# Layer-norm moments spread across the ScalarE operand-splitting work, with their scratch output and the phase 2 and 4 row order rearranged

A Trainium2 kernel in raw Bass, reviewed for correctness before it was run.

## The reference

~~~python
import numpy as np
import jax
import jax.numpy as jnp
def _softmax(x, axis=-1):
    return jax.nn.softmax(x, axis=axis)
def _gelu(x):
    return jax.nn.gelu(x, approximate=True)
def _silu(x):
    return jax.nn.silu(x)
def _sigmoid(x):
    return jax.nn.sigmoid(x)
def _layernorm(x, axis=-1, eps=1e-05):
    m = jnp.mean(x, axis=axis, keepdims=True)
    v = jnp.var(x, axis=axis, keepdims=True)
    return (x - m) / jnp.sqrt(v + eps)
def _scatter_add(tgt, idx, src, axis=0):
    return tgt.at[idx].add(src)
def _segment_sum(src, seg, n):
    return jax.ops.segment_sum(src, seg, n)
kernel_name = 'mk_adj_resnorm_d2_adj_r2_33b544'
def setup_inputs(seed: int=0):
    np.random.seed(seed)
    _w = jnp.asarray
    def _rec_inputs():
        import jax
        import jax.numpy as jnp
        _gk = jax.random.key(seed)
        x = -0.000929 + 1 * jax.random.normal(jax.random.fold_in(_gk, 1), (8192, 128), jnp.float32)
        _a = jax.random.bernoulli(jax.random.fold_in(_gk, 2), 0.000244141, (8192, 8192))
        _a = jnp.logical_or(_a, jnp.swapaxes(_a, -1, -2))
        _a = jnp.logical_or(_a, jnp.eye(8192, dtype=bool))
        _af = _a.astype(jnp.float32)
        _af = _af * jax.random.uniform(jax.random.fold_in(_gk, 3), (8192, 8192), jnp.float32, 0.05, 1)
        adj = _af
        return (x, adj)
    x, adj = _rec_inputs()
    def _L0_gnn_setup():
        import jax, jax.numpy as jnp
        import numpy as np
        N = 4096
        IN_DIM = 128
        OUT_DIM = 128
        key = jax.random.key(seed)
        k1, k2, k3, k4 = jax.random.split(key, 4)
        X = jax.random.normal(k1, (N, IN_DIM), dtype=jnp.float32)
        A = jax.random.uniform(k2, (N, N), dtype=jnp.float32)
        limit = float(np.sqrt(6.0 / (IN_DIM + OUT_DIM)))
        W = jax.random.uniform(k3, (OUT_DIM, IN_DIM), dtype=jnp.float32, minval=-limit, maxval=limit)
        b = jnp.zeros((OUT_DIM,), dtype=jnp.float32)
        return {'X': X, 'A': A, 'W': W, 'b': b}
    _L0_gnn_all = _L0_gnn_setup()
    _L0_gnn_in = {k: v for k, v in _L0_gnn_all.items() if k in ('W', 'b')}
    del _L0_gnn_all
    def _L1_gnn_setup():
        import jax, jax.numpy as jnp
        import numpy as np
        N = 8192
        F_IN = 128
        F_OUT = 128
        K = 3
        key = jax.random.key(seed)
        k1, k2, k3 = jax.random.split(key, 3)
        x = jax.random.normal(k1, (N, F_IN), dtype=jnp.float32)
        L_tilde = jax.random.normal(k2, (N, N), dtype=jnp.float32) / jnp.sqrt(jnp.float32(N))
        weight = jax.random.normal(k3, (K, F_IN, F_OUT), dtype=jnp.float32) * (1.0 / np.sqrt(F_IN))
        bias = jnp.zeros((F_OUT,), dtype=jnp.float32)
        return {'x': x, 'L_tilde': L_tilde, 'weight': weight, 'bias': bias}
    _L1_gnn_all = _L1_gnn_setup()
    _L1_gnn_in = {k: v for k, v in _L1_gnn_all.items() if k in ('weight', 'bias')}
    del _L1_gnn_all
    return {'x': x, 'adj': adj, 'L0_gnn_W': _L0_gnn_in['W'], 'L0_gnn_b': _L0_gnn_in['b'], 'L1_gnn_weight': _L1_gnn_in['weight'], 'L1_gnn_bias': _L1_gnn_in['bias']}
def reference(x, adj, L0_gnn_W, L0_gnn_b, L1_gnn_weight, L1_gnn_bias):
    import jax
    import jax.numpy as jnp
    def _L0_gnn_ref(X, A, W, b):
        import jax, jax.numpy as jnp
        import numpy as np
        N = 4096
        IN_DIM = 128
        OUT_DIM = 128
        A_hat = A + jnp.eye(A.shape[0], dtype=A.dtype)
        degree = A_hat.sum(axis=1)
        d_inv_sqrt = degree ** (-0.5)
        d_inv_sqrt = jnp.where(jnp.isinf(d_inv_sqrt), 0.0, d_inv_sqrt)
        A_norm = d_inv_sqrt[:, None] * A_hat * d_inv_sqrt[None, :]
        h = A_norm @ X
        return h @ W.T + b
    def _L1_gnn_ref(x, L_tilde, weight, bias):
        import jax, jax.numpy as jnp
        import numpy as np
        N = 8192
        F_IN = 128
        F_OUT = 128
        K = 3
        T_prev = x
        T_curr = L_tilde @ x
        out = T_prev @ weight[0]
        if K > 1:
            out = out + T_curr @ weight[1]
        for k in range(2, K):
            T_next = 2.0 * (L_tilde @ T_curr) - T_prev
            out = out + T_next @ weight[k]
            T_prev, T_curr = (T_curr, T_next)
        return out + bias
    x = _layernorm(x + _L0_gnn_ref(x, adj, L0_gnn_W, L0_gnn_b), axis=-1)
    x = _layernorm(x + _L1_gnn_ref(x, adj, L1_gnn_weight, L1_gnn_bias), axis=-1)
    return x
_drawn_inputs = setup_inputs
def setup_inputs(seed=0):
    import zlib
    import numpy as np
    out = dict(_drawn_inputs(seed))
    spreads = {'L0_gnn_b': (0.0, 0.1), 'L1_gnn_bias': (0.0, 0.335)}
    factors = {}
    for name, (base, spread) in spreads.items():
        noise = np.random.default_rng([zlib.crc32(name.encode()), seed]).standard_normal(out[name].shape)
        drawn = base * np.exp(spread * noise) if base else spread * noise
        out[name] = jnp.asarray(drawn.astype(out[name].dtype))
    for name, factor in factors.items():
        out[name] = (out[name] * factor).astype(out[name].dtype)
    return out
~~~

## The kernel before

This version passed the check below.

Parts that the change does not touch are left out, as marked.

~~~python
from contextlib import ExitStack
import concourse.bass as bass
from concourse import mybir
ALU = mybir.AluOpType
ACT = mybir.ActivationFunctionType
AX_X = mybir.AxisListType.X
F32 = mybir.dt.float32
F32R = mybir.dt.float32r
BF16 = mybir.dt.bfloat16
P = 128
Q = 32
NQ = P // Q
BLK = 1024
HALF = 512
CH = BLK // P
COLS_Q = BLK // NQ
GR = HALF // Q
TILE = HALF * BLK // P
STRIPS = HALF // P
DMAS = 4
COLS_T = COLS_Q // 2
GC = 2
NG = CH // GC
GSZ = GC * HALF
LN_EPS = 1e-5
def tri(n):
    return n * (n + 1) // 2
def build(nc, x, adj, w0, b0, w1, b1, out):
    N, D = x.shape
    NB = N // BLK
    assert D == P and adj.shape[0] == N and NB >= 2 * STRIPS and NB % 2 == 0
    WITH = tri(NB)
    STRICT = tri(NB - 1)
    def q_1(i, j): return tri(i - 2) + (i - 1) + j
    def q_2(r, m): return STRICT + tri(r) + m
    def q_3(i, j): return STRICT + WITH + tri(i) + j
    def q_4(r, m): return STRICT + 2 * WITH + tri(r) + m
    def a_1(i, j): return q_1(i, j)
    def a_2(r, m): return STRICT + tri(r) + m
    def a_3(i, j): return STRICT + WITH + tri(i - 1) + j
    def a_4(r, m): return 2 * STRICT + WITH + tri(r) + m
    def b_2(r, m): return tri(r - 1) + m
    def b_3(i, j): return STRICT + tri(i) + j
    MID = NB // 2
    with ExitStack() as ctx:
        def sb(name, shape, dt=F32):
            return ctx.enter_context(nc.sbuf_tensor(name, shape, dt))
        def ps(name, shape):
            return ctx.enter_context(nc.psum_tensor(name, shape, F32))
        def sem(name):
            return ctx.enter_context(nc.semaphore(name))
# ... lines 52 to 146 left out
        DVE_CONST = 4 + NQ + NQ + 2
# ... lines 148 to 172 left out
        def _(sp):
# ... lines 174 to 177 left out
            def free(semaphore, count):
                if not isinstance(count, int) or count > 0:
                    alone(sp.wait_ge(semaphore, count))
            def tile(t, i, j, q):
                free(nat_free[t], q)
                for a in range(NQ):
                    src = adj[bass.ds(i * BLK, BLK), bass.ds(j * BLK + a * COLS_Q + t * COLS_T, COLS_T)]
                    dst = nat[t][Q * a:Q * a + Q, :].rearrange("r (g c) -> r g c", g=2 * GR)
                    sp.dma_start(dst, src.rearrange("(g r) c -> r g c", r=Q)).then_inc(tile_in[t], 16)
# ... lines 187 to 189 left out
            def strips(h, i, j, count):
                free(strips_free[h], count)
                for s in range(STRIPS):
                    src = adj[bass.ds(i * BLK + h * HALF + s * P, P), bass.ds(j * BLK, BLK)]
                    sp.dma_start(strip_of(h, s), src).then_inc(strips_in[h], 16)
            def row_1(i, more=None, strips_left=False):
                if more is None:
                    with sp.Fori(0, i) as m:
                        for t in range(2):
                            tile(t, i, m, q_1(i, m))
                            strips(t, i, NB - 1 - m, NB * i + m)
                    if strips_left:
                        with sp.Fori(0, NB - 2 * i) as e:
                            for h in range(2):
                                strips(h, i, i + e, NB * i + i + e)
                else:
                    with sp.Fori(0, more) as m:
                        square(i, m, q_1(i, m))
# ... lines 208 to 213 left out
            with sp.Fori(1, NB) as j:
                for h in range(2):
                    strips(h, 0, j, j)
            row_1(1, strips_left=True)
            with sp.Fori(2, MID) as i:
                row_1(i, strips_left=True)
            row_1(MID)
            with sp.Fori(0, NB - MID - 1) as k:
                row_1(MID + 1 + k, 2 * k + 2)
            with sp.Fori(0, NB) as r:
                with sp.Fori(0, r + 1) as m:
                    square(NB - 1 - r, NB - 1 - m, q_2(r, m))
            with sp.Fori(0, NB) as i:
                with sp.Fori(0, i + 1) as j:
                    square(i, j, q_3(i, j))
            with sp.Fori(0, NB) as r:
                with sp.Fori(0, r + 1) as m:
                    square(NB - 1 - r, NB - 1 - m, q_4(r, m))
        @block.gpsimd
        def _(pool):
            nc.gpsimd.memset(ident[:], 0.0).then_inc(pool_const, 1)
            nc.gpsimd.memset(neg_half[:], -0.5).then_inc(pool_const, 1)
            pool.wait_ge(pool_const, 2)
            nc.gpsimd.affine_select(out=ident[:], in_=ident[:], compare_op=ALU.not_equal, fill=1.0, base=0,
                                    pattern=[[-1, P]], channel_multiplier=1).then_inc(pool_const, 1)
            def load_x(i):
                for a in range(NQ):
                    dst = xrow[Q * a:Q * a + Q, :].rearrange("c (b d) -> c b d", b=CH)
                    pool.dma_start(dst, node_rows(x, i, a)).then_inc(xrow_in, 16)
            def power(dst, src, signal):
                nc.gpsimd.tensor_tensor(dst[:], src[:], neg_half[:], ALU.pow).then_inc(signal, 1)
            def low_group(q, h, g, first=False):
                pool.wait_ge(high_set, 2 * NG * q + NG * h + g + 1)
                if not (first and h == 0 and g < 2):
                    pool.wait_ge(used, 2 * NG * q + NG * h + g - 1)
                nc.gpsimd.tensor_tensor(low[g % 2][:], at[g][:], high[g][:].bitcast(F32), ALU.subtract).then_inc(low_pool, 1)
            def low_half(w_h, w_l, src, row, half, w_high, w_low, blocks):
                alone(pool.wait_ge(w_high, 2 * blocks + half + 1))
                part_ = slice(half * HALF, (half + 1) * HALF)
                nc.gpsimd.tensor_tensor(w_l[:, part_], halfof(src, row, half), w_h[:, part_].bitcast(F32),
                                        ALU.subtract).then_inc(w_low, 1)
            def low_block(q, row, a=None, b=None, first=False):
                for t in range(2):
                    if a is not None:
                        low_half(wa_h, wa_l, dx_t, row, t, wa_high, wa_low, a)
                    if b is not None:
                        low_half(wb_h, wb_l, x1, row, t, wb_high, wb_low, b)
                    low_group(q, t, 1, first)
                    low_group(q, t, 3)
            load_x(0)
            pool.wait_ge(safe_set, 1)
            power(root, safe, root_set)
            pool.wait_ge(dx_set, 1)
            load_x(1)
            low_block(0, 0, a=0, first=True)
            pool.wait_ge(safe_set, 2)
            power(root, safe, root_set)
            def row_1(i, more):
                alone(pool.wait_ge(dx_set, i))
                load_x(i)
                with pool.Fori(0, more if more is not None else i) as j:
                    low_block(q_1(i, j), j, a=a_1(i, j))
                if more is not None:
                    with pool.Fori(0, NB - i) as m:
                        low_block(q_1(i, more + m), i - 1 - m, a=a_1(i, more + m))
                pool.wait_ge(safe_set, i + 1)
                power(root, safe, root_set)
            with pool.Fori(2, MID + 1) as i:
                row_1(i, None)
            with pool.Fori(0, NB - MID - 1) as k:
                row_1(MID + 1 + k, 2 * k + 2)
            def power_norm(rows):
                pool.wait_ge(var_set, rows + 1)
                power(rstd, var, root_set)
                pool.wait_ge(root_set, NB + rows + 1)
                nc.gpsimd.tensor_tensor(shift[:], mean[:], rstd[:], ALU.mult).then_inc(rstd_set, 1)
            def bias_x(r):
                pool.wait_ge(xrow_in, 16 * NQ * (NB + r + 1))
                nc.gpsimd.tensor_tensor(per_chunk(xrow[:]), per_chunk(xrow[:]), over_chunks(bias0[:]),
                                        ALU.add).then_inc(xb_set, 1)
            pool.wait_ge(dx_set, NB)
            load_x(NB - 1)
            low_block(q_2(0, 0), NB - 1, a=a_2(0, 0))
            pool.wait_ge(const_in, 16 * 4)
            bias_x(0)
            power_norm(0)
            pool.wait_ge(z_set, 1)
            load_x(NB - 2)
            low_block(q_2(1, 0), NB - 1, a=a_2(1, 0), b=b_2(1, 0))
            low_block(q_2(1, 1), NB - 2, a=a_2(1, 1))
            bias_x(1)
            with pool.Fori(2, NB) as r:
                low_block(q_2(r, 0), NB - 1, a=a_2(r, 0), b=b_2(r, 0))
                power_norm(r - 1)
                alone(pool.wait_ge(z_set, r))
                load_x(NB - 1 - r)
                with pool.Fori(1, r) as m:
                    low_block(q_2(r, m), NB - 1 - m, a=a_2(r, m), b=b_2(r, m))
                low_block(q_2(r, r), NB - 1 - r, a=a_2(r, r))
                bias_x(r)
            power_norm(NB - 1)
            low_block(q_3(0, 0), 0, b=b_3(0, 0))
            low_block(q_3(1, 0), 0, a=a_3(1, 0), b=b_3(1, 0))
            low_block(q_3(1, 1), 1, b=b_3(1, 1))
            with pool.Fori(2, NB) as i:
                with pool.Fori(0, i) as j:
                    low_block(q_3(i, j), j, a=a_3(i, j), b=b_3(i, j))
                low_block(q_3(i, i), i, b=b_3(i, i))
            low_block(q_4(0, 0), NB - 1, a=a_4(0, 0))
            with pool.Fori(1, NB) as r:
                low_block(q_4(r, 0), NB - 1, a=a_4(r, 0))
                power_norm(NB + r - 1)
                with pool.Fori(1, r + 1) as m:
                    low_block(q_4(r, m), NB - 1 - m, a=a_4(r, m))
            power_norm(2 * NB - 1)
        @block.scalar
        def _(act):
            def copy(dst, src):
                return nc.scalar.activation(dst, src, ACT.Copy)
            def high_group(q, h, g, first=False):
                act.wait_ge(turned, 2 * NG * q + NG * h + g + 1)
                if h == 1 or not first:
                    act.wait_ge(used, 2 * NG * q + NG * (h - 1) + g + 1)
                copy(high[g][:], at[g][:]).then_inc(high_set, 1)
            def high_half(w_h, src, row, t, w_high, last):
                if last is not None:
                    act.wait_ge(used, 2 * NG * last + NG * (t + 1))
                part_ = slice(t * HALF, (t + 1) * HALF)
                copy(w_h[:, part_], halfof(src, row, t)).then_inc(w_high, 1)
            def high_block(q, row, a=None, b=None, first=False, between=None, beside=None):
                for t in range(2):
                    if a is not None:
                        high_half(wa_h, dx_t, row, t, wa_high, a if a is not False else None)
                    if b is not None:
                        high_half(wb_h, x1, row, t, wb_high, b if b is not False else None)
                    for g in range(NG):
                        high_group(q, t, g, first)
                        if beside is not None:
                            beside(t, g)
                        if (t, g) == (0, 1) and between is not None:
                            between(0)
                            between(1)
                    act.sem_inc(nat_free[t], 1)
            ups = up_sum[:].rearrange("p (s j) -> p s j", j=NB)
            def strip(h, s, j, count):
                if s == 0:
                    act.wait_ge(strips_in[h], 16 * DMAS * (count + 1))
                summed = nc.scalar.activation(strip_of(h, s), strip_of(h, s), ACT.Copy,
                                              accum_out=ups[:, STRIPS * h + s, bass.ds(j, 1)])
                if s == STRIPS - 1:
                    summed.then_inc(strips_free[h], 1)
            def strips(j, count):
                for h in range(2):
                    for s in range(STRIPS):
                        strip(h, s, j, count)
            def take_h(i, h):
                act.wait_ge(used, 2 * NG * q_1(i, i) - 1 + h)
                copy(halfof(part, i, h), acc_a[:, h]).then_inc(a_taken[h], 1)
            def row_1(i, more=None, strips_left=False):
                act.wait_ge(sums_set, i)
                copy(ups[:, :, bass.ds(i - 1, 1)], zero_s[:].unsqueeze(2)).then_inc(up_zeroed, 1)
                first = isinstance(i, int) and i == 1
                def block_1(place, j, beside=None):
                    q = q_1(i, place)
                    high_block(q, j, a=False if first else q - 1, first=first, beside=beside)
                def pair(m, place, j):
                    block_1(place, j, beside=lambda t, g: strip(t, g, NB - 1 - m, NB * i + m))
                if first:
                    act.wait_ge(dx_set, 1)
                    pair(0, 0, 0)
                elif more is None:
                    with act.Fori(0, i) as m:
                        act.wait_ge(dx_set, m + 1)
                        pair(m, m, m)
                else:
                    with act.Fori(0, more) as m:
                        block_1(m, m)
# ... lines 391 to 398 left out
                        act.sem_inc(strips_in[h], 16 * DMAS)
                        act.sem_inc(strips_free[h], 1)
                take_h(i, 0)
                take_h(i, 1)
            act.wait_ge(dve_const, DVE_CONST)
            with act.Fori(0, NB) as j:
                strips(j, j)
            row_1(1, strips_left=True)
            with act.Fori(2, MID) as i:
                row_1(i, strips_left=True)
            row_1(MID)
            with act.Fori(0, NB - MID - 1) as k:
                row_1(MID + 1 + k, 2 * k + 2)
            def features(t, b):
                return t[:, b * P:(b + 1) * P]
            def moments(rows):
                for b in range(CH):
                    summed = nc.scalar.activation(features(s1, b), features(z, b), ACT.Copy, accum_out=sums[:, b:b + 1])
                summed.then_inc(sum_set, 1)
                act.wait_ge(sum_set, rows + 1)
                nc.scalar.activation(mean[:], sums[:], ACT.Copy, scale=-1.0 / D).then_inc(mean_set, 1)
                act.wait_ge(mean_set, rows + 1)
                for b in range(CH):
                    summed = nc.scalar.activation(features(s1, b), features(z, b), ACT.Square, bias=mean[:, b:b + 1],
                                                  accum_out=squares[:, b:b + 1])
                summed.then_inc(square_set, 1)
                act.wait_ge(square_set, rows + 1)
                nc.scalar.activation(var[:], squares[:], ACT.Copy, scale=1.0 / D, bias=LN_EPS).then_inc(var_set, 1)
            def scale(rows, dst, signal):
                act.wait_ge(rstd_set, rows + 1)
                for b in range(CH):
                    scaled = nc.scalar.activation(dst(b), features(z, b), ACT.Identity, scale=rstd[:, b:b + 1],
                                                  bias=shift[:, b:b + 1])
                scaled.then_inc(signal, 1)
            def norm_0(r):
                act.wait_ge(z_set, r + 1)
                moments(r)
                scale(r, lambda b: x1[:, bass.ds((NB - 1 - r) * BLK + b * P, P)], x1_set)
            def take_b(r, h):
                act.wait_ge(p0_set, 2 * r + h + 1)
                copy(halfof(part, NB - 1 - r, h), acc_b[:, h]).then_inc(b_taken[h], 1)
            act.wait_ge(dx_set, NB)
            high_block(q_2(0, 0), NB - 1, a=q_2(0, 0) - 1)
            norm_0(0)
            act.wait_ge(x1_set, 1)
            high_block(q_2(1, 0), NB - 1, a=q_2(1, 0) - 1, b=False)
            high_block(q_2(1, 1), NB - 2, a=q_2(1, 1) - 1)
            with act.Fori(2, NB) as r:
                high_block(q_2(r, 0), NB - 1, a=q_2(r, 0) - 1, b=q_2(r, 0) - 2, between=lambda h: take_b(r - 1, h))
                norm_0(r - 1)
                with act.Fori(1, r) as m:
                    act.wait_ge(x1_set, m + 1)
                    high_block(q_2(r, m), NB - 1 - m, a=q_2(r, m) - 1, b=q_2(r, m) - 1)
                high_block(q_2(r, r), NB - 1 - r, a=q_2(r, r) - 1)
            take_b(NB - 1, 0)
            take_b(NB - 1, 1)
            norm_0(NB - 1)
            def take_t(i):
                act.wait_ge(t_ps, i + 1)
                copy(blockof(dx_t, i), s0[:]).then_inc(t_set, 1)
                act.wait_ge(t_set, i + 1)
            def take_u(i, h):
                act.wait_ge(p0_set, 2 * NB + 2 * i + h + 1)
                copy(halfof(part, i, h), acc_a[:, h]).then_inc(a_taken[h], 1)
            act.wait_ge(x1_set, NB)
            high_block(q_3(0, 0), 0, b=q_3(0, 0) - 2)
            take_t(0)
            high_block(q_3(1, 0), 0, a=q_3(1, 0) - 2, b=q_3(1, 0) - 1)
            high_block(q_3(1, 1), 1, b=q_3(1, 1) - 1)
            with act.Fori(2, NB) as i:
                high_block(q_3(i, 0), 0, a=q_3(i, 0) - 2, b=q_3(i, 0) - 1, between=lambda h: take_u(i - 1, h))
                take_t(i - 1)
                with act.Fori(1, i) as j:
                    high_block(q_3(i, j), j, a=q_3(i, j) - 1, b=q_3(i, j) - 1)
                high_block(q_3(i, i), i, b=q_3(i, i) - 1)
            take_u(NB - 1, 0)
            take_u(NB - 1, 1)
            take_t(NB - 1)
            def stage_rows(r):
                if not isinstance(r, int):
                    act.wait_ge(out_ps, r)
                copy(xrow[:], blockof(x1, NB - 1 - r)).then_inc(rows_set, 1)
                copy(trow[:], blockof(dx_t, NB - 1 - r)).then_inc(rows_set, 1)
            def take_rows(r):
                act.wait_ge(rows_ps, 2 * r + 1)
                copy(xrow[:], s0[:]).then_inc(p12_set, 1)
                act.wait_ge(rows_ps, 2 * r + 2)
                copy(trow[:], s1[:]).then_inc(p12_set, 1)
            def store(r):
                scale(NB + r, lambda b: features(z, b), y_set)
                act.wait_ge(y_set, r + 1)
                for a in range(NQ):
                    src = z[Q * a:Q * a + Q, :].rearrange("c (b d) -> c b d", b=CH)
                    act.dma_start(node_rows(out, NB - 1 - r, a), src).then_inc(y_out, 16)
            def moments_1(r):
                act.wait_ge(s0_read, NB + r + 1)
                moments(NB + r)
            act.wait_ge(z_set, NB)
            high_block(q_4(0, 0), NB - 1, a=q_4(0, 0) - 2)
            stage_rows(0)
            take_rows(0)
            with act.Fori(1, NB) as r:
                high_block(q_4(r, 0), NB - 1, a=q_4(r, 0) - 1)
                moments_1(r - 1)
                stage_rows(r)
                store(r - 1)
                with act.Fori(1, r + 1) as m:
                    high_block(q_4(r, m), NB - 1 - m, a=q_4(r, m) - 1)
                take_rows(r)
            moments_1(NB - 1)
            store(NB - 1)
            act.wait_ge(y_out, 16 * NQ * NB)
        @block.vector
        def _(dve):
            nc.vector.memset(zero_s[:], 0.0).then_inc(dve_const, 1)
            nc.vector.memset(zeros[:], 0.0).then_inc(dve_const, 1)
            nc.vector.memset(ones_r[:].bitcast(F32), 1.0).then_inc(dve_const, 1)
            nc.vector.memset(blockof(part, 0), 0.0).then_inc(dve_const, 1)
            for q in range(NQ):
                nc.vector.memset(same_q[q][:], 0.0).then_inc(dve_const, 1)
            dve.wait_ge(pool_const, 3)
            dve.wait_ge(dve_const, 4 + NQ)
            for q in range(NQ):
                rows = slice(Q * q, Q * q + Q)
                corner = ident[rows, Q * q:Q * q + Q].unsqueeze(1).broadcast_to([Q, NQ, Q])
                nc.vector.tensor_copy(same_q[q][rows, :].rearrange("p (a c) -> p a c", a=NQ), corner).then_inc(dve_const, 1)
            nc.vector.tensor_copy(ident_r[:], ident[:]).then_inc(dve_const, 1)
            dve.wait_ge(w0_turned, 1)
            nc.vector.tensor_copy(w0t[:], s1[:, 0:D]).then_inc(dve_const, 1)
            def own_order(signal, start):
                count = [0]
# ... lines 530 to 533 left out
                return step
            def turn(q, h, g, first=False):
                if h == 1 or not first:
                    if g % 2:
                        dve.wait_ge(low_pool, NG * q + NG // 2 * (h - 1) + g // 2 + 1)
                    else:
                        dve.wait_ge(low_dve, NG * q + NG // 2 * (h - 1) + g // 2 + 1)
                half, pair = g % 2, g // 2
                src = nat[h][:].rearrange("p (g b c) -> p g b c", g=2 * GR, b=CH // 2)
                src = src[:, GR * half:GR * (half + 1), GC * pair:GC * (pair + 1)]
                dst = at[g][:].rearrange("p (b g r) -> p g b r", b=GC, g=GR)
                nc.vector.transpose(dst, src).then_inc(turned, 1)
            def low_group(q, h, g, first=False):
                dve.wait_ge(high_set, 2 * NG * q + NG * h + g + 1)
                if not (first and h == 0 and g < 2):
                    dve.wait_ge(used, 2 * NG * q + NG * h + g - 1)
                nc.vector.tensor_tensor(low[g % 2][:], at[g][:], high[g][:].bitcast(F32), ALU.subtract).then_inc(low_dve, 1)
            def tile(q, h, first=False, between=None, late=None):
                dve.wait_ge(tile_in[h], 16 * DMAS * (q + 1))
                for g in range(0, NG, 2):
                    turn(q, h, g, first)
                    turn(q, h, g + 1, first)
                    if g == 0 and between is not None:
                        between(0)
                    if g > 0 and late is not None:
                        late()
                    low_group(q, h, g, first)
                    if g == 0 and between is not None:
                        between(1)
            def both(q, first=False, between=None, late=None):
                tile(q, 0, first, between)
                tile(q, 1, first, late=late)
            STEPS1 = NQ + 3
            def row_1(i):
                step = own_order(steps1, STEPS1 * i)
                lower = not isinstance(i, int) or i > 0
                if lower:
                    for h in range(2):
                        dve.wait_ge(used, 2 * NG * q_1(i, i) - 1 + h)
                        if not isinstance(i, int):
                            dve.wait_ge(deg_ps, i)
                        nc.vector.tensor_copy(packed(p0, h), in_order(acc_b[:, h])).then_inc(low_taken, 1)
                for h in range(2):
                    dve.wait_ge(strips_free[h], NB * i + NB)
# ... lines 578 to 581 left out
                for a in range(NQ):
                    rows = slice(Q * a, Q * a + Q)
                    step(nc.vector.tensor_scalar(deg[rows, :], s1[rows, CH * a:CH * a + CH], 1.0, None, ALU.add))
                if lower:
                    step(nc.vector.tensor_tensor(deg[:], deg[:], s1[:, 2 * GR:2 * GR + CH], ALU.add))
                else:
                    step(nc.vector.tensor_scalar(deg[:], deg[:], 0.0, None, ALU.add))
                step(nc.vector.tensor_scalar(is0[:], deg[:], 0.0, None, ALU.is_equal))
                nc.vector.tensor_tensor(safe[:], deg[:], is0[:], ALU.add).then_inc(safe_set, 1)
                dve.wait_ge(safe_set, i + 1)
                step(nc.vector.tensor_scalar(is0[:], is0[:], -1.0, 1.0, ALU.mult, ALU.add))
                dve.wait_ge(root_set, i + 1)
                d_i = dcol[:, bass.ds(i * CH, CH)]
                nc.vector.tensor_tensor(d_i, root[:], is0[:], ALU.mult).then_inc(d_set, 1)
                dve.wait_ge(d_set, i + 1)
                dve.wait_ge(xrow_in, 16 * NQ * (i + 1))
                nc.vector.tensor_tensor(per_chunk(blockof(dx_t, i)), per_chunk(xrow[:]), over_features(d_i),
                                        ALU.mult).then_inc(dx_set, 1)
            ups = up_sum[:].rearrange("p (s j) -> p s j", j=NB)
            row_1(0)
            both(0, first=True)
            row_1(1)
            with dve.Fori(2, NB) as i:
                with dve.Fori(0, i) as j:
                    both(q_1(i, j))
                row_1(i)
            def h_half(r, h):
                alone(dve.wait_ge(used, 2 * NG * q_2(r, r) + 2 * NG - 1 + h))
                nc.vector.tensor_tensor(packed(p0, h), in_order(acc_a[:, h]), in_order(halfof(part, NB - 1 - r, h)),
                                        ALU.add).then_inc(p0_set, 1)
            def z_0(r):
                i = NB - 1 - r
                dve.wait_ge(z_ps, r + 1)
                if not isinstance(r, int) or r > 0:
                    dve.wait_ge(x1_set, r)
                nc.vector.tensor_tensor(per_chunk(z[:]), per_chunk(s0[:]), over_features(dcol[:, bass.ds(i * CH, CH)]),
                                        ALU.mult).then_inc(s0_read, 1)
                dve.wait_ge(s0_read, r + 1)
                dve.wait_ge(xb_set, r + 1)
                nc.vector.tensor_tensor(z[:], z[:], xrow[:], ALU.add).then_inc(z_set, 1)
            for h in range(2):
                dve.wait_ge(a_taken[h], NB - 1)
            both(q_2(0, 0))
            h_half(0, 0)
            h_half(0, 1)
            dve.wait_ge(p0_set, 2)
            nc.vector.memset(blockof(part, NB - 1), 0.0).then_inc(part_zero, 1)
            z_0(0)
            both(q_2(1, 0))
            both(q_2(1, 1))
            with dve.Fori(2, NB) as r:
                both(q_2(r, 0), between=lambda h: h_half(r - 1, h), late=lambda: z_0(r - 1))
                with dve.Fori(1, r + 1) as m:
                    both(q_2(r, m))
            h_half(NB - 1, 0)
            h_half(NB - 1, 1)
            z_0(NB - 1)
            def t_half(i, h):
                if not isinstance(i, int) or i > 0:
                    dve.wait_ge(t_ps, i)
                alone(dve.wait_ge(used, 2 * NG * q_3(i, i) + 2 * NG - 1 + h))
                nc.vector.tensor_tensor(packed(p0, h), in_order(acc_b[:, h]), in_order(halfof(part, i, h)),
                                        ALU.add).then_inc(p0_set, 1)
            dve.wait_ge(part_zero, 1)
            for h in range(2):
                dve.wait_ge(b_taken[h], NB - 1)
            both(q_3(0, 0))
            t_half(0, 0)
            t_half(0, 1)
            dve.wait_ge(p0_set, 2 * NB + 2)
            nc.vector.memset(blockof(part, 0), 0.0).then_inc(part_zero, 1)
            both(q_3(1, 0))
            both(q_3(1, 1))
            with dve.Fori(2, NB) as i:
                both(q_3(i, 0), between=lambda h: t_half(i - 1, h))
                with dve.Fori(1, i + 1) as j:
                    both(q_3(i, j))
            t_half(NB - 1, 0)
            t_half(NB - 1, 1)
            def u_half(r, h):
                alone(dve.wait_ge(used, 2 * NG * q_4(r, r) + 2 * NG - 1 + h))
                nc.vector.tensor_tensor(packed(p0, h), in_order(acc_a[:, h]), in_order(halfof(part, NB - 1 - r, h)),
                                        ALU.add).then_inc(u_read, 1)
            def t2(r):
                dve.wait_ge(u_read, 2 * r + 2)
                dve.wait_ge(p12_set, 2 * r + 1)
                nc.vector.scalar_tensor_tensor(out=p0[:], in0=p0[:], scalar=2.0, in1=xrow[:], op0=ALU.mult,
                                               op1=ALU.subtract).then_inc(t2_set, 1)
            def z_1(r):
                dve.wait_ge(out_ps, r + 1)
                if isinstance(r, int) and r == 0:
                    dve.wait_ge(x1_set, NB)
                else:
                    dve.wait_ge(y_out, 16 * NQ * r)
                nc.vector.tensor_tensor(z[:], s0[:], blockof(x1, NB - 1 - r), ALU.add).then_inc(s0_read, 1)
            dve.wait_ge(t_ps, NB)
            dve.wait_ge(part_zero, 2)
            for h in range(2):
                dve.wait_ge(a_taken[h], 2 * NB - 2)
            both(q_4(0, 0))
            def row_4(r):
                tile(q_4(r, 0), 0, between=lambda h: u_half(r - 1, h))
                t2(r - 1)
                tile(q_4(r, 0), 1, late=lambda: z_1(r - 1))
                with dve.Fori(1, r + 1) as m:
                    both(q_4(r, m))
            row_4(1)
            with dve.Fori(2, NB) as r:
                row_4(r)
            u_half(NB - 1, 0)
            u_half(NB - 1, 1)
# ... lines 693 to 695 left out
        def _(pe):
            def chunk(t, b):
                return t[:, b * P:(b + 1) * P]
            def clear(acc, h):
                for b in range(HALF // P):
                    pe.matmul(acc[:, h, b * P:(b + 1) * P], zeros[:], zeros[:], start=(b == 0), stop=False,
                              skip_group_check=True)
            def add(to, w, m, stop=False):
                return pe.matmul(to, w, m, start=False, stop=stop, skip_group_check=True)
            def tile(q, t, a=None, b=None, sums=False, diagonal=False, opening=None):
                for g in range(NG):
                    h, pair = g % 2, g // 2
                    if g < 2 and opening is not None:
                        opening(h)
                    pe.wait_ge(high_set, 2 * NG * q + NG * t + g + 1)
                    products = [(acc_b, wb_h, wb_l, wb_low, b), (acc_a, wa_h, wa_l, wa_low, a)]
                    products = [p for p in products if p[-1] is not None]
                    for acc, w_h, w_l, w_low, blocks in products:
                        if g == 0:
                            pe.wait_ge(w_low, 2 * blocks + t + 1)
                        for c in range(GC):
# ... lines 717 to 724 left out
                            add(acc[:, h], chunk(w_l, ch), high[g][:, cols])
                    if sums:
                        for c in range(GC):
                            add(acc_b[:, h], ones_r[:], high[g][:, c * HALF:(c + 1) * HALF])
                    pe.wait_ge(low_pool if g % 2 else low_dve, NG * q + NG // 2 * t + g // 2 + 1)
                    for c in range(GC):
                        cols = slice(c * HALF, (c + 1) * HALF)
                        for acc, w_h, w_l, w_low, blocks in products:
                            last = add(acc[:, h], chunk(w_h, CH // 2 * t + GC * pair + c), low[g % 2][:, cols], stop=True)
                        if sums:
                            last = add(acc_b[:, h], ones_r[:], low[g % 2][:, cols], stop=True)
                    last.then_inc(used, 1)
            pe.wait_ge(const_in, 16 * 4)
            pe.wait_ge(pool_const, 3)
            pe.transpose(s1[:, 0:D], z[:, 0:D], ident[:]).then_inc(w0_turned, 1)
            pe.wait_ge(dve_const, DVE_CONST)
            def degrees(i):
                pe.wait_ge(sums_set, i + 1)
                for q in range(NQ):
                    to = s1[:, 0:2 * GR].rearrange("p (s q) -> p q s", q=NQ)[:, q]
                    mm = pe.matmul(to, same_q[q][:], up1[:], start=(q == 0), stop=(q == NQ - 1), skip_group_check=True)
                if not isinstance(i, int) or i > 0:
# ... lines 747 to 769 left out
            def z_row(r):
                pe.wait_ge(p0_set, 2 * r + 2)
                if not isinstance(r, int) or r > 0:
                    pe.wait_ge(s0_read, r)
                for b in range(CH):
                    mm = pe.matmul(chunk(s0, b), chunk(p0, b), w0t[:], start=True, stop=True, skip_group_check=True)
# ... lines 776 to 805 left out
            def t_row(i):
                pe.wait_ge(p0_set, 2 * NB + 2 * i + 2)
                if isinstance(i, int) and i == 0:
                    pe.wait_ge(s0_read, NB)
                else:
                    pe.wait_ge(t_set, i)
# ... lines 812 to 842 left out
            def rows_back(r):
                pe.wait_ge(s0_read, NB + r)
                pe.wait_ge(rows_set, 2 * r + 2)
                for b in range(CH):
# ... lines 847 to 879 left out
_INPUTS = ["x", "adj", "L0_gnn_W", "L0_gnn_b", "L1_gnn_weight", "L1_gnn_bias"]
def kernel(**inputs):
# ... lines 882 to 886 left out
    for name in _INPUTS:
        a = np.ascontiguousarray(inputs[name])
        arrays[f"in_{name}"] = a
        args.append(nc.dram_tensor(f"in_{name}", a.shape, mybir.dt.from_np(a.dtype), kind="ExternalInput").ap())
    out = nc.dram_tensor("out_rows", arrays["in_x"].shape, F32, kind="ExternalOutput").ap()
# ... lines 892 to 894 left out
~~~

## The change

The layer-norm statistics of a finished row used to run as one burst on ScalarE between two adjacency blocks, which held up the high-part copies that TensorE waits for. The change cuts the moments into four pieces and issues one after each high group of the next block's first half. The normalisation that depends on them moves behind that block, and GPSIMD's `power_norm` moves into the block's second half. The throw-away elementwise output goes to `p0` instead of `s1`, so in phase 4 the rows for the transposes can be staged earlier. The first rows are peeled out of the loops.

~~~diff
--- before.py
+++ after.py
@@ -251,15 +251,17 @@
                 alone(pool.wait_ge(w_high, 2 * blocks + half + 1))
                 part_ = slice(half * HALF, (half + 1) * HALF)
                 nc.gpsimd.tensor_tensor(w_l[:, part_], halfof(src, row, half), w_h[:, part_].bitcast(F32),
                                         ALU.subtract).then_inc(w_low, 1)
-            def low_block(q, row, a=None, b=None, first=False):
+            def low_block(q, row, a=None, b=None, first=False, late=None):
                 for t in range(2):
                     if a is not None:
                         low_half(wa_h, wa_l, dx_t, row, t, wa_high, wa_low, a)
                     if b is not None:
                         low_half(wb_h, wb_l, x1, row, t, wb_high, wb_low, b)
                     low_group(q, t, 1, first)
+                    if t == 1 and late is not None:
+                        late()
                     low_group(q, t, 3)
             load_x(0)
             pool.wait_ge(safe_set, 1)
             power(root, safe, root_set)
@@ -301,17 +303,25 @@
             load_x(NB - 2)
             low_block(q_2(1, 0), NB - 1, a=a_2(1, 0), b=b_2(1, 0))
             low_block(q_2(1, 1), NB - 2, a=a_2(1, 1))
             bias_x(1)
-            with pool.Fori(2, NB) as r:
+            def row_2(r, longer):
                 low_block(q_2(r, 0), NB - 1, a=a_2(r, 0), b=b_2(r, 0))
-                power_norm(r - 1)
+                if not longer:
+                    power_norm(r - 1)
                 alone(pool.wait_ge(z_set, r))
                 load_x(NB - 1 - r)
-                with pool.Fori(1, r) as m:
-                    low_block(q_2(r, m), NB - 1 - m, a=a_2(r, m), b=b_2(r, m))
+                if longer:
+                    low_block(q_2(r, 1), NB - 2, a=a_2(r, 1), b=b_2(r, 1), late=lambda: power_norm(r - 1))
+                    with pool.Fori(2, r) as m:
+                        low_block(q_2(r, m), NB - 1 - m, a=a_2(r, m), b=b_2(r, m))
+                else:
+                    low_block(q_2(r, 1), NB - 2, a=a_2(r, 1), b=b_2(r, 1))
                 low_block(q_2(r, r), NB - 1 - r, a=a_2(r, r))
                 bias_x(r)
+            row_2(2, False)
+            with pool.Fori(3, NB) as r:
+                row_2(r, True)
             power_norm(NB - 1)
             low_block(q_3(0, 0), 0, b=b_3(0, 0))
             low_block(q_3(1, 0), 0, a=a_3(1, 0), b=b_3(1, 0))
             low_block(q_3(1, 1), 1, b=b_3(1, 1))
@@ -319,13 +329,17 @@
                 with pool.Fori(0, i) as j:
                     low_block(q_3(i, j), j, a=a_3(i, j), b=b_3(i, j))
                 low_block(q_3(i, i), i, b=b_3(i, i))
             low_block(q_4(0, 0), NB - 1, a=a_4(0, 0))
-            with pool.Fori(1, NB) as r:
+            def row_4(r, longer):
                 low_block(q_4(r, 0), NB - 1, a=a_4(r, 0))
-                power_norm(NB + r - 1)
-                with pool.Fori(1, r + 1) as m:
-                    low_block(q_4(r, m), NB - 1 - m, a=a_4(r, m))
+                low_block(q_4(r, 1), NB - 2, a=a_4(r, 1), late=lambda: power_norm(NB + r - 1))
+                if longer:
+                    with pool.Fori(2, r + 1) as m:
+                        low_block(q_4(r, m), NB - 1 - m, a=a_4(r, m))
+            row_4(1, False)
+            with pool.Fori(2, NB) as r:
+                row_4(r, True)
             power_norm(2 * NB - 1)
         @block.scalar
         def _(act):
             def copy(dst, src):
@@ -410,31 +424,41 @@
             with act.Fori(0, NB - MID - 1) as k:
                 row_1(MID + 1 + k, 2 * k + 2)
             def features(t, b):
                 return t[:, b * P:(b + 1) * P]
-            def moments(rows):
-                for b in range(CH):
-                    summed = nc.scalar.activation(features(s1, b), features(z, b), ACT.Copy, accum_out=sums[:, b:b + 1])
-                summed.then_inc(sum_set, 1)
-                act.wait_ge(sum_set, rows + 1)
-                nc.scalar.activation(mean[:], sums[:], ACT.Copy, scale=-1.0 / D).then_inc(mean_set, 1)
-                act.wait_ge(mean_set, rows + 1)
-                for b in range(CH):
-                    summed = nc.scalar.activation(features(s1, b), features(z, b), ACT.Square, bias=mean[:, b:b + 1],
-                                                  accum_out=squares[:, b:b + 1])
-                summed.then_inc(square_set, 1)
-                act.wait_ge(square_set, rows + 1)
-                nc.scalar.activation(var[:], squares[:], ACT.Copy, scale=1.0 / D, bias=LN_EPS).then_inc(var_set, 1)
+            def moments(rows, ready, k):
+                half = range(CH // 2) if k % 2 == 0 else range(CH // 2, CH)
+                if k == 0:
+                    act.wait_ge(*ready)
+                for b in half:
+                    if k < 2:
+                        summed = nc.scalar.activation(features(p0, b), features(z, b), ACT.Copy, accum_out=sums[:, b:b + 1])
+                    else:
+                        summed = nc.scalar.activation(features(p0, b), features(z, b), ACT.Square,
+                                                      bias=mean[:, b:b + 1], accum_out=squares[:, b:b + 1])
+                if k == 1:
+                    summed.then_inc(sum_set, 1)
+                    act.wait_ge(sum_set, rows + 1)
+                    nc.scalar.activation(mean[:], sums[:], ACT.Copy, scale=-1.0 / D).then_inc(mean_set, 1)
+                    act.wait_ge(mean_set, rows + 1)
+                if k == 3:
+                    summed.then_inc(square_set, 1)
+                    act.wait_ge(square_set, rows + 1)
+                    nc.scalar.activation(var[:], squares[:], ACT.Copy, scale=1.0 / D, bias=LN_EPS).then_inc(var_set, 1)
             def scale(rows, dst, signal):
                 act.wait_ge(rstd_set, rows + 1)
                 for b in range(CH):
                     scaled = nc.scalar.activation(dst(b), features(z, b), ACT.Identity, scale=rstd[:, b:b + 1],
                                                   bias=shift[:, b:b + 1])
                 scaled.then_inc(signal, 1)
+            def moments_0(r, k):
+                moments(r, (z_set, r + 1), k)
+            def x1_row(r):
+                scale(r, lambda b: x1[:, bass.ds((NB - 1 - r) * BLK + b * P, P)], x1_set)
             def norm_0(r):
-                act.wait_ge(z_set, r + 1)
-                moments(r)
-                scale(r, lambda b: x1[:, bass.ds((NB - 1 - r) * BLK + b * P, P)], x1_set)
+                for k in range(4):
+                    moments_0(r, k)
+                x1_row(r)
             def take_b(r, h):
                 act.wait_ge(p0_set, 2 * r + h + 1)
                 copy(halfof(part, NB - 1 - r, h), acc_b[:, h]).then_inc(b_taken[h], 1)
             act.wait_ge(dx_set, NB)
@@ -442,14 +466,24 @@
             norm_0(0)
             act.wait_ge(x1_set, 1)
             high_block(q_2(1, 0), NB - 1, a=q_2(1, 0) - 1, b=False)
             high_block(q_2(1, 1), NB - 2, a=q_2(1, 1) - 1)
-            with act.Fori(2, NB) as r:
+            def block_2(r, m, beside=None):
+                high_block(q_2(r, m), NB - 1 - m, a=q_2(r, m) - 1, b=q_2(r, m) - 1, beside=beside)
+            def block_20(r):
                 high_block(q_2(r, 0), NB - 1, a=q_2(r, 0) - 1, b=q_2(r, 0) - 2, between=lambda h: take_b(r - 1, h))
-                norm_0(r - 1)
-                with act.Fori(1, r) as m:
+            block_20(2)
+            norm_0(1)
+            act.wait_ge(x1_set, 2)
+            block_2(2, 1)
+            high_block(q_2(2, 2), NB - 3, a=q_2(2, 2) - 1)
+            with act.Fori(3, NB) as r:
+                block_20(r)
+                block_2(r, 1, beside=lambda t, g: moments_0(r - 1, g) if t == 0 else None)
+                x1_row(r - 1)
+                with act.Fori(2, r) as m:
                     act.wait_ge(x1_set, m + 1)
-                    high_block(q_2(r, m), NB - 1 - m, a=q_2(r, m) - 1, b=q_2(r, m) - 1)
+                    block_2(r, m)
                 high_block(q_2(r, r), NB - 1 - r, a=q_2(r, r) - 1)
             take_b(NB - 1, 0)
             take_b(NB - 1, 1)
             norm_0(NB - 1)
@@ -474,9 +508,9 @@
             take_u(NB - 1, 0)
             take_u(NB - 1, 1)
             take_t(NB - 1)
             def stage_rows(r):
-                if not isinstance(r, int):
+                if not isinstance(r, int) or r > 0:
                     act.wait_ge(out_ps, r)
                 copy(xrow[:], blockof(x1, NB - 1 - r)).then_inc(rows_set, 1)
                 copy(trow[:], blockof(dx_t, NB - 1 - r)).then_inc(rows_set, 1)
             def take_rows(r):
@@ -489,24 +523,29 @@
                 act.wait_ge(y_set, r + 1)
                 for a in range(NQ):
                     src = z[Q * a:Q * a + Q, :].rearrange("c (b d) -> c b d", b=CH)
                     act.dma_start(node_rows(out, NB - 1 - r, a), src).then_inc(y_out, 16)
-            def moments_1(r):
-                act.wait_ge(s0_read, NB + r + 1)
-                moments(NB + r)
+            def moments_1(r, k):
+                moments(NB + r, (s0_read, NB + r + 1), k)
             act.wait_ge(z_set, NB)
             high_block(q_4(0, 0), NB - 1, a=q_4(0, 0) - 2)
             stage_rows(0)
             take_rows(0)
-            with act.Fori(1, NB) as r:
+            def row_4(r, longer):
                 high_block(q_4(r, 0), NB - 1, a=q_4(r, 0) - 1)
-                moments_1(r - 1)
                 stage_rows(r)
+                high_block(q_4(r, 1), NB - 2, a=q_4(r, 1) - 1,
+                           beside=lambda t, g: moments_1(r - 1, g) if t == 0 else None)
                 store(r - 1)
-                with act.Fori(1, r + 1) as m:
-                    high_block(q_4(r, m), NB - 1 - m, a=q_4(r, m) - 1)
+                if longer:
+                    with act.Fori(2, r + 1) as m:
+                        high_block(q_4(r, m), NB - 1 - m, a=q_4(r, m) - 1)
                 take_rows(r)
-            moments_1(NB - 1)
+            row_4(1, False)
+            with act.Fori(2, NB) as r:
+                row_4(r, True)
+            for k in range(4):
+                moments_1(NB - 1, k)
             store(NB - 1)
             act.wait_ge(y_out, 16 * NQ * NB)
         @block.vector
         def _(dve):
@@ -605,8 +644,10 @@
                 with dve.Fori(0, i) as j:
                     both(q_1(i, j))
                 row_1(i)
             def h_half(r, h):
+                if h == 0 and (not isinstance(r, int) or r > 0):
+                    dve.wait_ge(var_set, r)
                 alone(dve.wait_ge(used, 2 * NG * q_2(r, r) + 2 * NG - 1 + h))
                 nc.vector.tensor_tensor(packed(p0, h), in_order(acc_a[:, h]), in_order(halfof(part, NB - 1 - r, h)),
                                         ALU.add).then_inc(p0_set, 1)
             def z_0(r):
@@ -638,8 +679,10 @@
             z_0(NB - 1)
             def t_half(i, h):
                 if not isinstance(i, int) or i > 0:
                     dve.wait_ge(t_ps, i)
+                if isinstance(i, int) and i == 0 and h == 0:
+                    dve.wait_ge(var_set, NB)
                 alone(dve.wait_ge(used, 2 * NG * q_3(i, i) + 2 * NG - 1 + h))
                 nc.vector.tensor_tensor(packed(p0, h), in_order(acc_b[:, h]), in_order(halfof(part, i, h)),
                                         ALU.add).then_inc(p0_set, 1)
             dve.wait_ge(part_zero, 1)
@@ -658,8 +701,10 @@
                     both(q_3(i, j))
             t_half(NB - 1, 0)
             t_half(NB - 1, 1)
             def u_half(r, h):
+                if h == 0 and (not isinstance(r, int) or r > 0):
+                    dve.wait_ge(var_set, NB + r)
                 alone(dve.wait_ge(used, 2 * NG * q_4(r, r) + 2 * NG - 1 + h))
                 nc.vector.tensor_tensor(packed(p0, h), in_order(acc_a[:, h]), in_order(halfof(part, NB - 1 - r, h)),
                                         ALU.add).then_inc(u_read, 1)
             def t2(r):
~~~

## The check

The check is the build for the chip, then a run in the instruction-level simulator with its race detector on. The run must end, and the outputs must be finite and agree with the reference within bounds. The ways it can end:

A. it passes
B. a data race: two accesses to the same memory (SBUF, PSUM or DRAM) that nothing orders, a PSUM bank conflict among them
C. a semaphore race: a wait that different increments can meet, or an increment or clear that is not ordered with a wait and can change what the wait sees
D. deadlock or hang: instructions wait on each other for ever, whether the build finds the cycle, the simulator stops, or the run times out
E. NaN or inf turns up in an output or on the way
F. wrong values: finite, but they differ from the reference by more than the check allows
G. a read of memory that was never written or still holds another tile's data, or an access out of bounds
H. the build refuses the kernel: no space, an operand or instruction that the hardware rules do not allow, or a check of the builder such as low-precision accumulation
I. the chip stops the program with an error

## The review, before the run

NB = 8, NG = 4, CH = 8, NQ = 4.

**`p0` as scratch (largest risk).** `p0` is now written by VectorE and ScalarE and read by TensorE.
- Phase 2, before the ScalarE write: `z_row(r)` reads `p0`, then come `z_ps`, `z_0(r)` and `z_set`. `moments_0(r, 0)` waits for `(z_set, r + 1)`, so the TensorE read is over.
- Phase 2, after it: `h_half(r, 0)` overwrites `p0` and now has `dve.wait_ge(var_set, r)`. Count r means moments 0..r-1 are done. The h=1 half follows in VectorE program order.
- The loop passes `r - 1`, which is not an int, so the wait is emitted. The tail `h_half(7, 0)` waits for 7, reached in row 7's block 1.
- Phase 3: `t_half(0, 0)` waits for `var_set` 8, so `norm_0(7)` is covered.
- Phase 4: `moments_1(r)` waits for `s0_read` NB+r+1. That comes from `z_1(r)`, which waits for `out_ps` r+1, after TensorE's last use of `p0`. `u_half(r, 0)` waits for NB+r, which is 8 + r increments. `u_half(0)` needs no wait, because phase 3 already took 8.

No value left in `p0` is needed once the moments start, since both halves are rewritten each row.

**`stage_rows(r)` before the moments.** It overwrites `xrow` and `trow` and now relies on `act.wait_ge(out_ps, r)` alone. `t2(r-1)` reads `xrow` and signals `t2_set`; the output matmuls read `trow` and end in `out_ps`. The guard became `or r > 0`, so peeled row 1 waits too. TensorE may now write `s1` before the moments run, which is safe because they no longer touch `s1`. The `t2_set` wait on TensorE is in hidden lines and was already needed.

**Deadlock.**
- Phase 2, r ≥ 3: ScalarE waits for `z_set` r inside block (r,1). `z_0(r-1)` is issued by VectorE in block (r,0), t=1. It needs `x1_set` r-1, given in row r-1.
- `power_norm(r-1)` sits between GPSIMD's groups 1 and 3 of t=1. It needs `var_set` r, given after high group 3 of t=0, whose `used` wait needs only the previous block.
- `x1_row(r-1)` follows the last high group of t=1, which waits for `used` only through t=0. It does not depend on the low group GPSIMD holds back.
- Phase 4 has the same shape. `z_1(r)` waits for `y_out` 64r from `store(r-1)`, issued in row r; `z_1(r)` itself runs in row r+1.

**Data order of x1.** Block (r,1) uses x1 row 1. Row 2 has `act.wait_ge(x1_set, 2)` first and is peeled with the old `norm_0(1)` order. From row 3 that row is old. The loop m = 2..r-1 waits for m+1 ≤ r, which `x1_row(r-1)` reaches.

**Small buffers.** `sums`, `mean` and `squares` keep their self-waits at k=1 and k=3. `mean` and `var` are overwritten only after `rstd_set` of the previous row. `rstd` and `shift` are rewritten after a chain through `x1_set` or `y_out`. `z` is rewritten after `x1_set` r or `y_out`.

**Trip counts.** Phase 2 `Fori(2, r)` starts at r=3 and phase 4 `Fori(2, r + 1)` at r=2, so neither loop is empty. Block order and the `a_2`, `b_2`, `a_4` indices match the old sequence on ScalarE and GPSIMD. `root_set`, `var_set` and `rstd_set` totals are unchanged.

**Shapes and numerics.** `features(p0, b)` covers 8 × 128 columns, the width `chunk(p0, b)` uses. Accumulation order within each chunk is unchanged.

**Least trust:** `p0` shared by three engines, followed by register pressure from a third unrolled block in the ScalarE loop body, which cannot be seen here. The new wait ahead of `alone(...)` matches the existing `t_half` pattern.

A 88%, B 4%, C 1%, D 3%, E 0.5%, F 1%, G 0.5%, H 1.5%, I 0.5%
Forecast: A.

## The result

The version passed the check.

## An earlier try

An earlier version of this change failed with a data race:

~~~text
RaceCondition: Single-core race (core 0)
WRITE(xrow) without proper synchronization with prior op READ(xrow) which is PE instruction #9315, but this WRITE is only synchronized with PE instructions through #9313.
Prior Instruction I-8290 :  PE Matmult out=[dt.float32@s0_set:[[1024, 128], [1, 128]]] in=[dt.float32@cheb_set:[[384, 128], [1, 128]], dt.float32@xrow_set:[[1024, 128], [1, 128]]] start_tensor_calc=False stop_tensor_calc=False tile_size=(128, 128) tile_position=(0, 0) 
Current Instruction I-4411 : ACT Activation out=[dt.float32@xrow_set:[[1024, 128], [1, 1024]]] in=[dt.float32@x1_set+6144:[[8192, 128], [1, 1024]], 0, 1, 0] func=ActivationFunctionType.Copy  update:S[rows_set]++1
~~~

From that version to this one:

~~~diff
--- before.py
+++ after.py
@@ -503,19 +503,19 @@
                 high_block(q_3(i, 0), 0, a=q_3(i, 0) - 2, b=q_3(i, 0) - 1, between=lambda h: take_u(i - 1, h))
                 take_t(i - 1)
                 with act.Fori(1, i) as j:
                     high_block(q_3(i, j), j, a=q_3(i, j) - 1, b=q_3(i, j) - 1)
                 high_block(q_3(i, i), i, b=q_3(i, i) - 1)
             take_u(NB - 1, 0)
             take_u(NB - 1, 1)
             take_t(NB - 1)
             def stage_rows(r):
-                if not isinstance(r, int):
+                if not isinstance(r, int) or r > 0:
                     act.wait_ge(out_ps, r)
                 copy(xrow[:], blockof(x1, NB - 1 - r)).then_inc(rows_set, 1)
                 copy(trow[:], blockof(dx_t, NB - 1 - r)).then_inc(rows_set, 1)
             def take_rows(r):
                 act.wait_ge(rows_ps, 2 * r + 1)
                 copy(xrow[:], s0[:]).then_inc(p12_set, 1)
                 act.wait_ge(rows_ps, 2 * r + 2)
                 copy(trow[:], s1[:]).then_inc(p12_set, 1)
             def store(r):
~~~

## Which parts matter

Each of these was run through the same check:

- the change without its part at lines 446 to 478 (from `with act.Fori(2, NB) as r:`) of the kernel before: deadlocked ("DeadlockException: Deadlock detected! / simulate(): machine quiescent with 5 timeline(s) still parked — deadlock: /   core 0 I-1665: parked on SemWait { wait: SyncWait { sync_type: semaphore, id: 117, ant_name: Some("wa_high"), wait_mode: sem_ge_reg, wait_value: None, wait_reg: Some("Pool_tmp_1663") }, receive_overhead_ns: 8 }")
- the change without its part at lines 609 to 662 (from `alone(dve.wait_ge(used, 2 * NG * q_2(r, r) + 2 * NG - 1 + h))`) of the kernel before: passed the check

## Why

The version passed. The earlier try settles one of its risky places and a run with a part left out settles a second. A third is narrowed by another run and the rest by reading.

**Staging `xrow` before the moments (settled by the earlier try).** In the kernel before, `moments_1(r - 1)` stood ahead of `stage_rows(r)`. It waited for `s0_read` NB + r, which `z_1(r - 1)` signals after its own wait on `out_ps`. The loop trip also took the explicit `out_ps` wait, because `r` was not an int.

The change puts `stage_rows(r)` ahead of the moments and peels row 1 as `row_4(1, False)`. With the guard `if not isinstance(r, int):` both orderings vanish for the int 1. The race report fits that call: its source is `x1_set+6144`, which is 6 × 1024, block NB - 1 - r = 6 with NB = 8, so r = 1. The write was synchronised with PE only through #9313, and the read of `xrow` was #9315. With `if not isinstance(r, int) or r > 0:` the call waits for `out_ps` 1, and the version passes.

**Where the normalisation sits on two engines (settled by the run without lines 446 to 478).** That run puts ScalarE's old phase 2 order back and keeps GPSIMD's new order.
- ScalarE code order in row r: the (r,0) block, then `norm_0(r - 1)`, which waits for `rstd_set` r, then the (r,1) block, which increments `wa_high`.
- GPSIMD code order for r ≥ 3: `low_block(q_2(r, 1), …)` first waits for `wa_high` in `low_half`. `power_norm(r - 1)`, which increments `rstd_set`, comes later, in t = 1.

Each holds what the other waits for. By the code the first such row is r = 3, since `row_2(2, False)` keeps the old order. There a_2(3, 1) = 28 + 6 + 1 = 35, so GPSIMD needs 71 and only 70 have been given. The tool names a GPSIMD wait on `wa_high` against a register, which fits.

In the full change `x1_row(r - 1)` comes after all high halves and groups of (r,1). GPSIMD can then pass `low_half` and group 1 of t = 1 and reach `power_norm`. Besides `z_set`, the moments themselves need the t = 0 high groups, whose `used` counts come from the previous half.

**`p0` as moment scratch.** The change adds waits on `var_set` in `h_half`, `t_half` and `u_half`. The run without lines 609 to 662 drops all three and passes, so this check does not need them. A longer chain already orders the writes:
- `h_half(r, 0)` waits for `used` through most of block (r, r).
- TensorE gives those counts after `high_set` of that block.
- ScalarE issues those copies after `moments_0(r - 1, k)`.

The same holds for `t_half(0, 0)`, because `norm_0(NB - 1)` precedes the first q_3 block. It holds for `u_half(r, 0)`, even at r = 1, because the moments sit in t = 0 and the wait reaches into t = 1. A moment piece placed after the high groups that `used` counts would break this chain and could make the waits necessary (not run).

In the other direction, ScalarE's scratch writes must follow TensorE's reads of `p0`. `act.wait_ge(*ready)` does that through `z_set` or `s0_read`.

**`x1` order.** Dropping m = 1 from the waiting loop is safe: `act.wait_ge(x1_set, 2)` stands in row 2, and from row 3 the loop waits for m + 1 ≤ r, which `x1_row(r - 1)` reaches.

**Not settled.** Most of TensorE's phase 4 code is left out, so that `out_ps` comes after every read of `p0`, `xrow` and `trow` rests on the clean race check. The run without lines 446 to 478 also reverts the guard at line 478, but its deadlock fits phase 2 and says nothing about the guard. Old GPSIMD order with new ScalarE order was not run. No timing is shown.

## On a chip

With the `var_set` waits or without them, the `p0` ordering rests on a later ScalarE instruction's increment covering earlier ScalarE writes, since no scratch write but the last of a pass carries an increment; the Trainium skill's "PSUM — Partial Sum Buffer" page calls that queue strict FIFO, but no chip run is shown. Whether spreading the moments saves time on a chip, and how close the device's values come, rests on nothing shown.

## The review in hindsight

The forecast was right. Two steps decided it. The first was the reading that "The guard became `or r > 0`, so peeled row 1 waits too", which is the line that separates this version from the failed try. The second was the placing of `x1_row(r-1)` after the last high group of t = 1. The run with ScalarE's old order deadlocks when that placing is lost.

One thing was left undone, though nothing said was wrong, in the treatment of `p0`, which was also named as the place deserving the least trust. The review wrote "`h_half(r, 0)` overwrites `p0` and now has `dve.wait_ge(var_set, r)`" and took the new wait as the thing that orders the accesses. The existing wait on `used` in the next line was not followed back through `high_set` to ScalarE's program order. That chain was visible, and the run without the three waits passed. On that side the risk was therefore smaller than its place at the head of the list suggests, while at `xrow` an earlier try did fail.

The review also said the output matmuls read `trow`; the race report shows one reading `xrow`. Those TensorE lines are left out above, so that is no fault of the reading.

## What to carry to other kernels

When a loop's first trip is peeled, look for every `isinstance(r, int)` guard the peeled call now meets: a wait meant to be skipped only for row 0 is also skipped for an int 1. When a block moves ahead of another, list the waits it inherited from what used to stand before it.

When a result's producer on one engine is moved later, check that its consumer comes behind whatever the producer now waits for; moving the producer alone deadlocked here. Before crediting a new wait with the ordering, follow the existing semaphores back, because it may be redundant; a clean run of this check without it does not show that it may be dropped on a chip.
